# A change to a kernel

A Trainium2 kernel in raw Bass. Each change is traced through the code before it is run; then its result is given, and at the end why.

## The inputs

The reference program's inputs, by name, type and shape:

~~~text
L0_attn_a_x: float32 [2, 1024, 256]
L0_attn_a_Wq: float32 [256, 256]
L0_attn_a_Wk: float32 [256, 64]
L0_attn_a_Wv: float32 [256, 64]
L0_attn_a_Wo: float32 [256, 256]
L0_attn_a_b_out: float32 [256]
L0_attn_b_W_in: float32 [768, 256]
L0_attn_b_b_in: float32 [768]
L0_attn_b_W_out: float32 [256, 256]
L0_attn_b_b_out: float32 [256]
L0_ffn_Wr: float32 [256, 4]
L0_ffn_br: float32 [4]
L0_ffn_Wg: float32 [4, 256, 1024]
L0_ffn_Wu: float32 [4, 256, 1024]
L0_ffn_Wd: float32 [4, 1024, 256]
L1_attn_a_Wq: float32 [256, 256]
L1_attn_a_bq: float32 [256]
L1_attn_a_Wk: float32 [256, 256]
L1_attn_a_bk: float32 [256]
L1_attn_a_Wv: float32 [256, 256]
L1_attn_a_bv: float32 [256]
L1_attn_a_Wo: float32 [256, 256]
L1_attn_a_bo: float32 [256]
L1_attn_b_Wq: float32 [256, 256]
L1_attn_b_bq: float32 [256]
L1_attn_b_Wk: float32 [64, 256]
L1_attn_b_bk: float32 [64]
L1_attn_b_Wv: float32 [64, 256]
L1_attn_b_bv: float32 [64]
L1_attn_b_Wo: float32 [256, 256]
L1_attn_b_bo: float32 [256]
L1_ffn_gate_w: float32 [256, 8]
L1_ffn_w_gate: float32 [8, 256, 176]
L1_ffn_w_up: float32 [8, 256, 176]
L1_ffn_w_down: float32 [8, 176, 256]
L1_ffn_sw_gate: float32 [256, 352]
L1_ffn_sw_up: float32 [256, 352]
L1_ffn_sw_down: float32 [352, 256]
~~~

## The kernel

This version passes the check below. Parts that the changes do not touch are left out, as marked.

~~~python
from contextlib import ExitStack
import concourse.bass as bass
from concourse import mybir
ALU = mybir.AluOpType
ACT = mybir.ActivationFunctionType
AX_X = mybir.AxisListType.X
F32 = mybir.dt.float32
BF16 = mybir.dt.bfloat16
U32 = mybir.dt.uint32
P = 128
D = 256
FT = D // P
NB, SEQ = 2, 1024
NTOK = NB * SEQ
NT = NTOK // P
BT = SEQ // P
NG = NT // 4
LN_EPS = 1e-5
L1_TILES = 2 * NT + 8 - 1
RING = 3
# ... lines 21 to 28 stand in the diff
GROUPS = [(0,), (1,), (2, 3), (4,), (5,), (6,), (7,), (8,), (9,), (10, 11)]
MAX_STEPS = [(0, i, h) for i in range(4) for h in (0, 2)] + [(1, i, h) for i in range(4, 8) for h in range(GQ)]
SLOTS = 3
ST_BANK, ACC_BANK, TURN_BANK = 4, 6, 7
# ... lines 33 to 37 left out
class Core:
    def __init__(self, nc, ctx):
        self.nc, self.ctx, self.shared, self.counted = nc, ctx, {}, {}
        self.x = self.sb("x_res", [P, NT, D], F32)
        self.yn = self.sb("y_norm", [P, NT, D], F32)
        self.yt = self.sb("y_t", [P, FT, NTOK], F32)
        self.cx_pad = self.sb("ctx", [P, NT * D + D], F32)
        self.cx = self.cx_pad[:, 0:NT * D]
        self.stats = self.sb("ln_stats", [P, NT, 6], F32)
        self.mv = self.sb("ln_mv", [P, NT, 2], F32)
        self.rstd = self.sb("ln_rstd", [P, NT], F32)
        self.vareps = self.sb("ln_vareps", [P, NT], F32)
        self.mhalf = self.sb("minus_half", [P, NT], F32)
        self.half = self.sb("plus_half", [P, NT], F32)
        self.identf = self.sb("identf", [P, P], F32)
        self.identb = self.sb("identb", [P, P], BF16)
        self.region = {"w": self.sb("region_w", [P, 24576], F32), "a": self.sb("region_a", [P, 11450], F32)}
        self.psum = ctx.enter_context(nc.psum_tensor("psum", [P, 8, 512], F32))
        self.bank = [self.psum[:, i, :] for i in range(8)]
        self.sorted = nc.dram_tensor("sorted_rows", [L1_TILES * P, D], F32, kind="Internal").ap()
        self.results = nc.dram_tensor("result_rows", [L1_TILES * P, D], F32, kind="Internal").ap()
        self.zeros_out = self.sem("zeros_out")
    def sb(self, name, shape, dt):
        return self.ctx.enter_context(self.nc.sbuf_tensor(name, shape, dt))
    def sem(self, name):
        return self.ctx.enter_context(self.nc.semaphore(name))
# ... lines 64 to 67 left out
class Carve:
    def __init__(self, region, at=0):
        self.region, self.at = region, at
    def take(self, free, dt=F32, parts=P):
        n = 1
        for f in free:
            n *= f
        words = n if dt == F32 else (n + 1) // 2
        v = self.region[0:parts, self.at:self.at + words]
        self.at += words
        assert self.at <= self.region.shape[1], self.at
        if dt != F32:
            v = v.bitcast(dt)
        if len(free) == 2:
            v = v.rearrange("p (a b) -> p a b", a=free[0])
        if len(free) == 3:
            v = v.rearrange("p (a b c) -> p a b c", a=free[0], b=free[1])
        return v
# ... lines 86 to 88 left out
class Counted:
    def __init__(self, sem, base):
        self.sem, self.base = sem, base
    def at(self, n):
        return n + self.base if self.base else n
class Stage:
    def count(self, c, kind, **totals):
        counted = []
        for name, total in totals.items():
            key = f"{kind}_{name}"
            sem, base = c.counted.get(key) or (c.sem(key), 0)
            counted.append(Counted(sem, base))
            c.counted[key] = (sem, base + total)
        return counted
# ... lines 103 to 109 left out
class Start(Stage):
    def __init__(self, c, x, identf, identb):
        self.c, self.x_dram, self.identf, self.identb = c, x, identf, identb
        self.x_in = [c.sem(f"x_in{g}") for g in range(NG)]
        self.const_in = c.sem("const_in")
        self.consts = c.sem("consts_set")
        self.zeros = c.cx_pad[:, NT * D:NT * D + D]
    def sync(self, sp):
# ... lines 118 to 122 left out
        sp.dma_start(c.identb[:, :], self.identb).then_inc(self.const_in, 16)
# ... lines 124 to 138 left out
class LayerNorm(Stage):
    def __init__(self, c, k, before):
        self.c, self.k, self.before = c, k, before
        self.stat = c.shared_sem("ln_stat")
        self.aggr = c.shared_sem("ln_aggr")
        self.veps = c.shared_sem("ln_veps")
        self.rstd = c.shared_sem("ln_rstd")
        self.norm = c.shared_sem("ln_norm")
        self.turned = c.shared_sem("ln_turned")
        self.yt0 = c.shared_sem("ln_yt0")
        self.yt1 = c.shared_sem("ln_yt1")
# ... lines 150 to 154 left out
    def vector(self, dve):
# ... lines 156 to 162 left out
        def normalize(g):
            dve.wait_ge(self.rstd, NG * k + g + 1)
            for t in range(4 * g, 4 * g + 4):
                dve.tensor_scalar(c.yn[:, t, :], c.x[:, t, :], c.mv[:, t, 0:1], c.rstd[:, t:t + 1],
                                  ALU.subtract, ALU.mult).then_inc(self.norm, 1)
        def copies(g):
# ... lines 169 to 208 left out
class Project(Stage):
    def __init__(self, c, k, source, w, before):
        self.c, self.k, self.source, self.w, self.before = c, k, source, w, before
        self.turned = c.shared_sem("project_turned")
        self.ot0 = c.shared_sem("project_ot0")
        self.ot1 = c.shared_sem("project_ot1")
        self.prod = c.shared_sem("project_prod")
        self.added = c.shared_sem("project_added")
    def tensor(self, pe):
# ... lines 218 to 227 left out
        def multiply(g):
            pe.wait_ge(self.ot0, NG * k + g + 1)
            pe.wait_ge(self.ot1, NG * k + g + 1)
            for q in range(4):
# ... lines 232 to 237 left out
                mm.then_inc(self.prod, 1)
# ... lines 239 to 255 left out
    def finish_vector(self, dve, g):
# ... lines 257 to 259 left out
        for t in range(4 * g, 4 * g + 4):
            dve.wait_ge(self.prod, NT * k + t + 1)
            dve.tensor_tensor(c.x[:, t, :], c.bank[t % 4][:, 0:D], c.x[:, t, :], ALU.add).then_inc(self.added, 1)
        dve.wait_ge(self.added, NT * k + 4 * g + 4)
    def region_free(self, sp):
        sp.wait_ge(self.added, NT * (self.k + 1))
# ... lines 266 to 281 stand in the diff
        r = Carve(c.region["a"])
        self.wo = r.take([FT, D])
# ... lines 284 to 293 stand in the diff
        self.rden = r.take([4, GQ])
        yn, yt = Carve(c.yn.rearrange("p t d -> p (t d)")), Carve(c.yt[:, 0, :])
        self.qp_words = [at.take([GQ * SEQ // 2]) for at in (yn, yn, yt)]
        self.qp = [words.bitcast(BF16).rearrange("p (h t) -> p h t", h=GQ) for words in self.qp_words]
        both = r.at
        self.w = r.take([FT, 3 * P])
        self.cos = r.take([BT, hd])
        self.sin = r.take([BT, hd])
        self.bias = r.take([3 * P])
        cx = Carve(c.cx)
        self.rot = [cx.take([QK_COLS]) for _ in range(2)]
        self.rotb = [cx.take([QK_COLS]) for _ in range(2)]
        self.qk = [cx.take([QK_COLS]) for _ in range(4)]
        self.rest = [cx.take([512]) for _ in range(2)]
        self.parts = [r.take([3, 512], BF16) for _ in range(3)]
        r = Carve(c.region["a"], both)
# ... lines 310 to 324 stand in the diff
        self.m_in = [self.m_in0, self.m_in1]
    def all_parts_out(self, eng):
        for s in self.parts_out:
# ... lines 328 to 331 left out
    def every_unit(self, eng, unit, ahead=1):
        unit(0, 0, left=self.units - 1)
        rounds = (self.units - 1 - ahead) // SLOTS
        with eng.Fori(0, rounds) as k:
            for i in range(1, SLOTS + 1):
# ... lines 337 to 343 left out
    def turned_out(self, u, half):
        if half == 0:
            return u * 4 + 3
        return u * 4 + (4 if isinstance(u, int) and u == self.units - 1 else 6)
    def sync(self, sp):
        d, hd = self.dram, self.hd
        for dst, src in ((self.w, d["w"].rearrange("(f p) n -> p f n", p=P)),
                         (self.cos, d["tables"][0].rearrange("(t p) n -> p t n", p=P)),
                         (self.sin, d["tables"][1].rearrange("(t p) n -> p t n", p=P)),
                         (self.bias, d["bias"].partition_broadcast(P))):
            sp.dma_start(dst, src).then_inc(self.w_in.sem, 16)
        for dst, src in ((self.wo, d["wo"].rearrange("(f p) n -> p f n", p=P)),
# ... lines 356 to 374 stand in the diff
            b, at = divmod(512 * g, SEQ)
            rows = P if f < FT else QK_COLS - D
            if f < FT:
                dst = self.q_dram[:, b * D + P * f:b * D + P * f + P, at:at + 512]
            else:
                dst = self.k_dram[:, b * rows:b * rows + rows, at:at + 512]
            sp.wait_ge(self.part1.sem, self.part1.at(n + 1))
            sp.wait_ge(self.part2.sem, self.part2.at(n + 1))
            sp.wait_ge(self.part3.sem, self.part3.at(n + 1))
            sp.dma_start(dst.rearrange("a f t -> f a t"), self.parts[n % 3][0:rows, :, :])\
# ... lines 385 to 403 stand in the diff
                self.side_loads.pop(0)(sp)
        self.every_unit(sp, unit, ahead=2)
        if self.late_loads:
            sp.wait_ge(self.pv.sem, self.pv.at(self.units * len(COLS)))
        for late in self.late_loads:
            late(sp)
    def gpsimd(self, pool):
        c, hd = self.c, self.hd
# ... lines 412 to 428 stand in the diff
        v_flat = self.v.rearrange("p u b d -> p (u b d)")
        def copy_v(u, slot):
# ... lines 431 to 441 stand in the diff
                    pool.wait_ge(self.exp.sem, self.exp.at(u * len(STEPS) + (s + 1)))
                    pool.nop(nofuse=True)
# ... lines 444 to 452 stand in the diff
        heads = QK_COLS // hd
        by_head = lambda z: z.rearrange("p (n d) -> p n d", d=hd)
        dve.wait_ge(self.w_in.sem, self.w_in.at(64))
        if hd != 8:
            dve.tensor_tensor(self.cos, self.cos, self.sin, ALU.add).then_inc(self.rotm.sem, 1)
        def rotate(t):
# ... lines 459 to 465 left out
            dve.wait_ge(self.prod.sem, self.prod.at(t + 1))
# ... lines 467 to 470 left out
            if hd == 8:
                h = hd // 2
                dve.tensor_tensor(aa, z, cos, ALU.mult).then_inc(self.rotm.sem, 1)
                dve.tensor_tensor(bb[:, :, 0:h], z[:, :, h:hd], over(self.sin[:, bt, 0:h], 1, heads),
                                  ALU.mult).then_inc(self.rotm.sem, 1)
                dve.tensor_tensor(bb[:, :, h:hd], z[:, :, 0:h], over(self.sin[:, bt, h:hd], 1, heads),
                                  ALU.mult).then_inc(self.rotm.sem, 1)
                dve.tensor_copy(v, zv).then_inc(self.v_done.sem, 1)
                dve.wait_ge(self.rotm.sem, self.rotm.at(3 * t + 3))
                dve.tensor_tensor(out, aa, bb, ALU.add).then_inc(self.qk_done.sem, 1)
            else:
                dve.tensor_tensor(aa, z, by_head(self.bias[:, 0:QK_COLS]), ALU.add).then_inc(self.rotm.sem, 1)
                dve.tensor_tensor(v, zv, by_head(self.bias[:, QK_COLS:3 * P]), ALU.add).then_inc(self.v_done.sem, 1)
                dve.wait_ge(self.rotm.sem, self.rotm.at(t + 2))
                dve.tensor_tensor(out, aa, cos, ALU.mult).then_inc(self.qk_done.sem, 1)
# ... lines 486 to 488 left out
        def cut_first(n):
            z, parts, rest = of(n)
# ... lines 491 to 493 left out
            dve.tensor_tensor(rest, z, parts[:, 0, :], ALU.subtract).then_inc(self.rest_done.sem, 1)
        def cut_second(n):
            z, parts, rest = of(n)
            dve.wait_ge(self.part2.sem, self.part2.at(n + 1))
            dve.tensor_tensor(parts[:, 2, :], rest, parts[:, 1, :], ALU.subtract).then_inc(self.part3.sem, 1)
# ... lines 499 to 508 left out
        def maxima(u, k0, k1):
            for k in range(k0, k1):
                half, i, h = MAX_STEPS[k]
# ... lines 512 to 536 stand in the diff
                dve.wait_ge(self.m_in[half].sem, self.m_in[half].at(u * 16))
            dve.tensor_copy(self.mrows[half][0:3 * GQ, :],
                            c.bank[TURN_BANK][0:3 * GQ, 0:256].bitcast(BF16)).then_inc(self.m_chain.sem, 1)
        def normalize(u, half):
            z = c.bank[TURN_BANK].rearrange("p (i h e) -> p i h e", i=4, e=32)
            at = u * (GQ * hd) + (u // self.nkv) * (BT * D - D) + 4 * half * D
            dst = c.cx_pad[:, bass.ds(at, 4 * D)].rearrange("p (i n) -> p i n", i=4)[:, :, 0:GQ * hd]
            dve.wait_ge(self.tb.sem, self.tb.at(self.turned_out(u, half)))
            dve.reciprocal(self.rden, z[:, :, :, hd]).then_inc(self.den.sem, 1)
            dve.wait_ge(self.den.sem, self.den.at(u * 2 + half + 1))
            dve.tensor_tensor(dst.rearrange("p i (h d) -> p i h d", d=hd), z[:, :, :, 0:hd],
                              over(self.rden, 3, hd), ALU.mult).then_inc(self.drained.sem, 1)
        def unit(u, slot, left):
# ... lines 550 to 556 stand in the diff
            if left:
                maxima(u + 1, 2, 4)
# ... lines 559 to 575 stand in the diff
        dve.wait_ge(self.biased.sem, self.biased.at(NT))
    def scalar(self, act):
        c = self.c
        def first(n):
# ... lines 580 to 597 left out
        def acc_out(u, half):
            act.wait_ge(self.pv.sem, self.pv.at(u * len(COLS) + (len(COLS) if half else 4)))
# ... lines 600 to 602 left out
        def unit(u, slot, left):
            first = isinstance(u, int) and u == 0
            for s, (i, j, col) in enumerate(STEPS):
                act.wait_ge(self.st.sem, self.st.at(u * len(STEPS) + s + 1))
                if not (first and col < P_RING):
                    act.wait_ge(self.pv.sem, self.pv.at(u * len(COLS) + (col + 1 - P_RING)))
# ... lines 609 to 617 left out
    def tensor(self, pe):
        c, hd = self.c, self.hd
        pe.wait_ge(self.w_in.sem, self.w_in.at(64))
# ... lines 621 to 632 left out
        for g in range(NG):
            self.ln.ready(pe, g)
            for t in range(4 * g, 4 * g + 4):
                if t >= 4:
                    pe.wait_ge(self.rotm.sem, self.rotm.at(3 * (t - 3) if hd == 8 else t - 2))
# ... lines 638 to 640 left out
                                   start=(f == 0), stop=(f == FT - 1))
                mm.then_inc(self.prod.sem, 1)
            if g:
                turn(g - 1)
# ... lines 645 to 674 stand in the diff
                pe.wait_ge(self.drained.sem, self.drained.at(u * 2 - 1))
            for i in range(4):
                mm = pe.transpose(c.bank[TURN_BANK].bitcast(BF16)[:, P * i:P * i + P], self.mparts[half][:, i, :],
                                  c.identb[:, :])
            mm.then_inc(self.tb.sem, 1)
        def turn_out(u, half):
            pe.wait_ge(self.acc_out.sem, self.acc_out.at(u * 2 + half + 1))
            if half and not (isinstance(u, int) and u == self.units - 1):
                pe.wait_ge(self.m_chain.sem, self.m_chain.at(u * 2 + 4))
            elif half:
                pe.wait_ge(self.drained.sem, self.drained.at(u * 2 + 1))
            elif isinstance(u, int) and u == 0:
                pe.wait_ge(self.m_chain.sem, self.m_chain.at(2))
# ... lines 688 to 693 left out
        def scores(u, s, slot, first):
            i, j, col = STEPS[s]
            if s == 0 or s == 10:
                rows_in = self.m_in[0 if s == 0 else 1]
                pe.wait_ge(rows_in.sem, rows_in.at((u + 1) * 16))
# ... lines 699 to 706 stand in the diff
            for col in group:
                half, j = COLS[col]
                if col == 0:
                    pe.wait_ge(self.vp_in.sem, self.vp_in.at(u + 1))
                if col == 4 or (col == 0 and not first):
# ... lines 712 to 715 left out
                lo = max(j - 4 * half, 0)
                for h in range(GQ):
                    mm = pe.matmul(c.bank[ACC_BANK][32 * h:32 * h + 32, P * lo:512], self.vp[slot][:, j, :],
                                   self.p[col % P_RING][:, h, lo:4, :], start=(j == 0), stop=(j == 4 * half + 3))
                mm.then_inc(self.pv.sem, 1)
        def maxima_at(s, first, left):
            if first:
                steps = [(0, k) for k in range(12, len(MAX_STEPS))] + [(1, k) for k in range(len(MAX_STEPS))]
                lo, hi = (2 * i if i < 8 else 16 + -(-(i - 8) * 5 // 7) for i in (s, s + 1))
                return steps[lo:hi]
            if not left or s not in MAX_AT or MAX_AT.index(s) >= len(MAX_STEPS):
                return []
            return [(1, MAX_AT.index(s))]
        def unit(u, slot, left):
# ... lines 730 to 745 stand in the diff
                    elif not first:
                        values(u - 1, VALUES_AT[s], (slot - 1) % SLOTS, False)
        for k in range(8):
            max_scores(0, k, 0)
        pe.wait_ge(self.rest_done.sem, self.rest_done.at(3 * NG))
        turn_max(0, 0)
        for k in range(8, 12):
            max_scores(0, k, 0)
        self.every_unit(pe, unit)
        values(self.units - 1, GROUPS[-1], (self.units - 1) % SLOTS, False)
        turn_out(self.units - 1, 1)
    def source(self, t, f):
        return self.c.cx[:, D * t + P * f:D * t + P * f + P]
    def finished(self, pe, g):
        if g == 0:
            pe.wait_ge(self.drained.sem, self.drained.at(2 * self.units))
class Routing(Stage):
    def __init__(self, c, kind, ln, experts, top, w, bias, const, carve, **more):
        self.c, self.ln, self.e, self.top, self.dram_w, self.dram_b = c, ln, experts, top, w, bias
# ... lines 765 to 775 left out
        self.z, self.pr, self.left, self.eq, self.place = t(), t(), t(), t(), t()
# ... lines 777 to 800 left out
    def sync(self, sp):
        sp.dma_start(self.w, self.dram_w.rearrange("(f p) e -> p f e", p=P)).then_inc(self.w_in.sem, 16)
        if self.dram_b is not None:
            sp.dma_start(self.b, self.dram_b.partition_broadcast(P)).then_inc(self.w_in.sem, 16)
        q = self.const
        for dst, src in ((self.lower, q["lower"]), (self.ones, q["ones"]),
                         (self.edges, q["edges"].partition_broadcast(P)),
                         (self.numbers, q["numbers"][0:self.tiles].partition_broadcast(P))):
            sp.dma_start(dst, src).then_inc(self.const_in.sem, 16)
    def w_loaded(self, eng):
        eng.wait_ge(self.w_in.sem, self.w_in.at(32 if self.dram_b is not None else 16))
# ... lines 812 to 814 left out
    def tensor(self, pe):
# ... lines 816 to 822 left out
        mm.then_inc(self.prod.sem, 1)
# ... lines 824 to 826 left out
        mm.then_inc(self.prod.sem, 1)
    def scalar(self, act):
        act.wait_ge(self.prod.sem, self.prod.at(1))
# ... lines 830 to 836 left out
    def choose(self, dve):
# ... lines 838 to 842 left out
        dve.wait_ge(self.prod.sem, self.prod.at(2))
# ... lines 844 to 849 left out
        dve.tensor_tensor(self.z, self.z, wide(self.s), ALU.subtract).then_inc(self.shifted.sem, 1)
# ... lines 851 to 855 left out
        left = self.pr
        for k in range(self.top):
# ... lines 858 to 863 left out
            if k + 1 < self.top:
# ... lines 865 to 867 left out
                left = self.left
# ... lines 869 to 872 left out
    def count_before(self, pe):
        e, before = self.e, self.c.bank[3]
        pe.wait_ge(self.const_in.sem, self.const_in.at(64))
        pe.wait_ge(self.hits.sem, self.hits.at(1))
        pe.matmul(before[:, 0:NT * e], self.lower, self.hitb.rearrange("p t e -> p (t e)"), start=True, stop=False,
                  skip_group_check=True)
        pe.matmul(before[:, NT * e:NT * e + e], self.ones, self.hitb[:, NT - 1, :], start=False, stop=False,
                  skip_group_check=True)
# ... lines 881 to 887 left out
        before = self.c.bank[3][:, 0:e * (NT + 1)].rearrange("p (t e) -> p t e", e=e)
# ... lines 889 to 926 left out
    def finish_vector(self, dve, g):
        c = self.c
        dve.wait_ge(self.gathered[g].sem, self.gathered[g].at(64 * self.top))
        for k, done in enumerate(self.added):
            for t in range(4 * g, 4 * g + 4):
                dve.scalar_tensor_tensor(out=c.x[:, t, :], in0=self.back[k][:, t, :], scalar=self.weight[k][:, t:t + 1],
                                         in1=c.x[:, t, :], op0=ALU.mult, op1=ALU.add).then_inc(done.sem, 1)
            dve.wait_ge(done.sem, done.at(4 * g + 4))
    def done(self, eng, g):
# ... lines 936 to 938 left out
class Routed(Routing):
    def __init__(self, c, ln, experts, weights, w, bias, const, carve):
        tiles = NT + experts - 1
        super().__init__(
            c, "routed", ln, experts, 1, w, bias, const, carve, y_in=16 * tiles, y_turned=tiles, y_set=tiles,
            gprod=2 * tiles, uprod=2 * tiles, silu=2 * tiles, h_done=2 * tiles, h_turned=2 * tiles, ht0=tiles,
            ht1=tiles, down=tiles, o_set=tiles, o_out=16 * tiles, gathered0=64, gathered1=64, gathered2=64,
            gathered3=64, added=NT)
        (self.y_in, self.y_turned, self.y_set, self.gprod, self.uprod, self.silu, self.h_done, self.h_turned,
         self.ht0, self.ht1, self.down, self.o_set, self.o_out, *gathered, added) = self.more
        self.gathered, self.added, self.back = gathered, [added], [c.yn]
        self.weights, self.hidden = weights, weights.hidden // experts
        self.wg, self.wu = weights.wg, weights.wu
        self.wd = weights.wd.rearrange("p j d -> p (j d)")
        assert self.hidden == 1024
        r = carve
        self.y = r.take([D])
        self.yt = r.take([FT, P])
        self.g = r.take([self.hidden])
        self.h = r.take([self.hidden])
        self.ht = r.take([self.hidden // P, P])
        self.o = r.take([D])
# ... lines 961 to 965 left out
    def sync(self, sp):
# ... lines 967 to 969 left out
        def load(k):
            sp.dma_start(self.y, c.sorted[bass.ds(k * P, P), :]).then_inc(self.y_in.sem, 16)
        def store(k):
            sp.wait_ge(self.o_set.sem, self.o_set.at(k + 1))
            sp.dma_start(c.results[bass.ds(k * P, P), :], self.o).then_inc(self.o_out.sem, 16)
# ... lines 975 to 1087 left out
class TopTwo(Routing):
    def __init__(self, c, ln, experts, weights, w, const, carve):
# ... lines 1090 to 1106 left out
        take = lambda free: [r.take(free) for _ in range(RING)]
# ... lines 1108 to 1152 left out
        for slot in self.o_out:
            eng.wait_ge(slot.sem, slot.at(16 * (self.tiles // RING)))
    def shared_steps(self, groups, up, down):
        m = self.weights.shared_tiles
        lo, hi = groups[0] * m, groups[-1] * m + m
# ... lines 1158 to 1162 left out
    def tensor(self, pe):
# ... lines 1164 to 1178 left out
        def shared_down(n):
# ... lines 1180 to 1184 left out
            for q in range(4):
                mm = pe.matmul(c.bank[4 + q // 2][:, D * (q % 2):D * (q % 2) + D], self.sh[n % 3][0:m, P * q:P * q + P],
                               w.sd[0:m, j, :], start=(j == 0 and q % 2 == 0), stop=(j == w.shared_tiles - 1),
                               skip_group_check=True)
# ... lines 1189 to 1307 left out
class KeyedSum(Stage):
    def __init__(self, c, name, ln, w, bias, cos, sin, wo, bias_out):
        self.c, self.ln = c, ln
        self.dram = (w, bias, cos, sin, wo, bias_out)
        r = Carve(c.region["a"])
        self.w = r.take([FT, 3 * D])
        self.bias = r.take([3 * D])
        self.cos = r.take([BT, P])
        self.sin = r.take([BT, P])
        self.wo = r.take([FT, D])
        self.bias_out = r.take([D])
        self.k = r.take([NT, D])
        self.ta = [r.take([2, P]) for _ in range(2)]
        self.tb = [r.take([2, P]) for _ in range(2)]
        self.ws = [r.take([FT, D]) for _ in range(NB)]
        self.ones = r.take([1])
        self.ss = r.take([NT])
        self.norm = r.take([NT])
        self.rnorm = r.take([NT])
        (self.w_in, self.prod, self.lin, self.v_done, self.cosm, self.sinm, self.rot, self.square, self.root,
         self.floor, self.rec, self.kv, self.sums, self.scaled, self.xy, self.biased, self.one) = (
            c.sem(f"{name}_{n}") for n in
            "w_in prod lin v_done cosm sinm rot square root floor rec kv sums scaled xy biased one".split())
    def sync(self, sp):
        w, bias, cos, sin, wo, bias_out = self.dram
        for dst, src in ((self.w, w.rearrange("(f p) n -> p f n", p=P)), (self.bias, bias.partition_broadcast(P)),
                         (self.cos, cos.rearrange("(t p) n -> p t n", p=P)),
                         (self.sin, sin.rearrange("(t p) n -> p t n", p=P)),
                         (self.wo, wo.rearrange("(f p) n -> p f n", p=P)),
                         (self.bias_out, bias_out.partition_broadcast(P))):
# ... lines 1338 to 1446 left out
class LinearAttention(Stage):
    HEAD = 16
    EPS = 1e-6
    def __init__(self, c, name, ln, wq, wkv, bq, bkv, wo, bo, decay, block, member, at):
        self.c, self.ln = c, ln
        self.dram = (wq, wkv, bq, bkv, wo, bo, decay, block, member)
        r = Carve(c.region["a"])
        self.wq = r.take([FT, D])
        self.wkv = r.take([FT, 2 * D])
        self.wo = r.take([FT, D])
        self.bq = r.take([FT])
        self.bkv = r.take([2 * D])
        self.bo = r.take([D])
        self.decay = r.take([BT])
        self.block = r.take([P])
        self.member = r.take([P // self.HEAD])
        self.kt = [r.take([D]) for _ in range(2)]
        self.nh = P // self.HEAD
        self.bd = [r.take([FT, P + self.nh]) for _ in range(NB)]
        self.den = [r.take([FT, self.nh]) for _ in range(2)]
        self.rden = [r.take([FT, self.nh]) for _ in range(2)]
        self.k = r.take([NT, D])
        r = Carve(c.region["w"], at)
        self.v = r.take([NT, FT, P + 1])
        self.qt = r.take([FT, NTOK])
        (self.w_in, self.qprod, self.q_done, self.kvprod, self.k_lin, self.v_done, self.k_done, self.one,
         self.sums, self.bd_done, self.outp, self.dn, self.rc, self.rd, self.o_done, self.biased) = (
            c.sem(f"{name}_{n}") for n in
            "w_in qprod q_done kvprod k_lin v_done k_done one sums bd_done outp dn rc rd o_done biased".split())
    def sync(self, sp):
        wq, wkv, bq, bkv, wo, bo, decay, block, member = self.dram
        for dst, src in ((self.wq, wq.rearrange("(f p) n -> p f n", p=P)),
# ... lines 1479 to 1482 left out
            sp.dma_start(dst, src).then_inc(self.w_in, 16)
    W_IN = 9 * 16
    def gpsimd(self, pool):
        c = self.c
        pool.wait_ge(self.w_in, self.W_IN)
# ... lines 1488 to 1491 left out
    def tensor(self, pe):
        c, nh = self.c, self.nh
        pe.wait_ge(self.w_in, self.W_IN)
# ... lines 1495 to 1529 left out
    def scalar(self, act):
        c = self.c
        act.wait_ge(self.w_in, self.W_IN)
        for g in range(NG):
            for o in range(FT):
                act.wait_ge(self.qprod, FT * g + o + 1)
                act.activation(self.qt[:, o, 512 * g:512 * g + 512], c.bank[o][:, :], ACT.Relu,
                               bias=self.bq[:, o:o + 1]).then_inc(self.q_done, 1)
    def vector(self, dve):
        c, nh = self.c, self.nh
        dve.wait_ge(self.w_in, self.W_IN)
        halves = lambda z: z.rearrange("p (f e) -> p f e", f=FT)
        for t in range(NT):
# ... lines 1543 to 1550 left out
            dve.tensor_scalar(self.k[:, t, :], self.kt[t % 2], 0.0, self.decay[:, t % BT:t % BT + 1], ALU.max,
                              ALU.mult).then_inc(self.k_done, 1)
        for b in range(NB):
            dve.wait_ge(self.sums, b + 1)
            for f in range(FT):
                z = c.bank[4 + b][:, D * f:D * f + P + 1]
                dve.tensor_tensor(self.bd[b][:, f, 0:P], z[:, 0:P], self.block, ALU.mult).then_inc(self.bd_done, 1)
                dve.tensor_scalar(self.bd[b][:, f, P:P + nh], self.member, z[:, P:P + 1], None,
                                  ALU.mult).then_inc(self.bd_done, 1)
        for t in range(NT):
# ... lines 1561 to 1564 left out
            dve.tensor_scalar(den, z[:, :, P:P + nh], decay, self.EPS, ALU.mult, ALU.add).then_inc(self.dn, 1)
# ... lines 1566 to 1568 left out
            dve.tensor_scalar(den, rden, decay, None, ALU.mult).then_inc(self.rd, 1)
            dve.wait_ge(self.rd, t + 1)
            dve.tensor_tensor(c.cx[:, D * t:D * t + D].rearrange("p (f h e) -> p f h e", f=FT, h=nh),
                              z[:, :, 0:P].rearrange("p f (h e) -> p f h e", h=nh), over(den, 3, self.HEAD),
                              ALU.mult).then_inc(self.o_done, 1)
# ... lines 1574 to 1578 left out
class Weights(Stage):
    def __init__(self, c, name, wg, wu, wd, hidden):
        self.c, self.hidden, self.dram = c, hidden, (wg, wu, wd)
        r = Carve(c.region["w"])
        self.nj = hidden // P
        self.wg, self.wu, self.wd = r.take([FT, hidden]), r.take([FT, hidden]), r.take([self.nj, D])
        self.end = r.at
        self.loaded = c.sem(name + "_loaded")
# ... lines 1587 to 1589 left out
    def loads(self):
        wg, wu, wd = self.dram
        return [lambda sp, dst=dst, src=src: sp.dma_start(dst, src).then_inc(self.loaded, 16)
# ... lines 1593 to 1597 left out
class SharedWeights(Stage):
    def __init__(self, c, name, wgu, wd, sg, su, sd):
        self.ln = None
        self.c, self.dram = c, (wgu, wd, sg, su, sd)
        self.experts, self.hidden, self.shared = wd.shape[0], wd.shape[1], sd.shape[0]
        self.shared_tiles = -(-self.shared // P)
        r = Carve(c.region["w"])
        self.wgu = r.take([FT, self.experts * 2 * self.hidden])
        self.wd0, self.wd1 = r.take([self.experts * D]), r.take([self.experts * D])
        self.sg, self.su, self.sd = r.take([FT, self.shared]), r.take([FT, self.shared]), r.take([self.shared_tiles, D])
        self.end = r.at
        self.loaded = c.sem(name + "_loaded")
        self.padded = c.sem(name + "_padded")
# ... lines 1611 to 1615 left out
    def sync(self, sp):
# ... lines 1617 to 1620 left out
        rest = self.hidden - P
        by_expert = lambda v: v.rearrange("p (e d) -> p e d", d=D)
        for dst, src in ((self.sg, sg.rearrange("(f p) n -> p f n", p=P)), (self.su, su.rearrange("(f p) n -> p f n", p=P)),
# ... lines 1624 to 1630 left out
            sp.dma_start(dst, src).then_inc(self.loaded, 16)
    def wait(self, eng):
        eng.wait_ge(self.loaded, 16 * 7)
class After(Stage):
    def __init__(self, stage):
        self.stage = stage
    def sync(self, sp):
        self.stage.region_free(sp)
class Finish(Stage):
    def __init__(self, c, out, before):
        self.c, self.out, self.before, self.out_done = c, out, before, c.sem("out_done")
# ... lines 1642 to 1653 left out
def build(nc, t, out):
    with ExitStack() as ctx:
# ... lines 1656 to 1670 left out
            p = Project(c, counts["project"], mixer.source, w, mixer.finished)
            counts["project"] += 1
            stages.append(p)
            last[0] = p
# ... lines 1675 to 1681 stand in the diff
            ln = begin(name)
            m = TopTwo(c, ln, n, weights, t[w], t, Carve(c.region["a"]))
            stages.append(m)
            last[0] = m
        def routed(name, weights, n, w, bias):
            ln = begin(name)
            m = Routed(c, ln, n, weights, t[w], t[bias], t, Carve(c.region["a"]))
# ... lines 1689 to 1720 left out
        def _(sp):
# ... lines 1722 to 1724 left out
        def _(pool):
# ... lines 1726 to 1728 left out
        def _(act):
# ... lines 1730 to 1732 left out
        def _(pe):
# ... lines 1734 to 1736 left out
        def _(dve):
# ... lines 1738 to 1804 left out
~~~

## The check

Each version is built for the chip and then run in the instruction-level simulator with its race detector on. The run must end, and the outputs must be finite and agree with the reference within bounds. A version can fail by a data race, a semaphore race, a deadlock, NaN or inf, wrong values, a read of memory that it has not written, or a refusal by the build. The simulator fills memory that was never written with NaN and refuses most reads of bytes that still belong to an earlier tile.

## Change 1, to the kernel above

~~~diff
--- before.py
+++ after.py
@@ -21,8 +21,6 @@
 GQ = 4
 QK_COLS = D + D // GQ
 NEG = -1e30
-KROWS = 96
-SROWS = KROWS + 3
 COLS = [(half, j) for half in range(2) for j in range(4 * half + 4)]
 STEPS = [(i, j, c) for c, (half, j) in enumerate(COLS) for i in range(max(j, 4 * half), 4 * half + 4)]
 LAST_STEP = [max(s for s, step in enumerate(STEPS) if step[2] == c) for c in range(len(COLS))]
@@ -266,16 +264,19 @@
     def done(self, eng, g):
         eng.wait_ge(self.added, NT * self.k + 4 * g + 4)
 class Attention(Stage):
-    def __init__(self, c, name, ln, hd, w, wo, tables, bias, bias_out, mask_q, side_loads, late_loads):
+    def __init__(self, c, name, ln, hd, w, wo, tables, bias, bias_out, mask_q, identb, side_loads, late_loads):
         self.c, self.ln, self.hd = c, ln, hd
         self.nkv = D // GQ // hd
         self.units = NB * self.nkv
         self.scale = float(hd) ** -0.5
         self.side_loads, self.late_loads = side_loads, late_loads
-        self.dram = dict(w=w, wo=wo, tables=tables, bias=bias, bias_out=bias_out, mq=mask_q)
-        pairs = [(a, b) for a in range(3) for b in range(3)]
-        self.terms = pairs if hd == 8 else [(a, b) for a, b in pairs if a + b <= 2]
-        assert len(self.terms) * hd <= KROWS
+        self.dram = dict(w=w, wo=wo, tables=tables, bias=bias, bias_out=bias_out, mq=mask_q, identb=identb)
+        self.terms = [(a, b) for a in range(3) for b in range(3) if a + b <= 2]
+        self.krows = len(self.terms) * hd
+        self.srows = self.krows + 3
+        self.max_at = 64 if self.srows <= 64 else 0
+        self.copies = (0, 64) if self.max_at else (0,)
+        assert self.srows <= P
         nc = c.nc
         self.q_dram = nc.dram_tensor(name + "_q", [3, NB * D, SEQ], BF16, kind="Internal").ap()
         self.k_dram = nc.dram_tensor(name + "_k", [3, NB * D // GQ, SEQ], BF16, kind="Internal").ap()
@@ -284,10 +285,11 @@
         self.v = r.take([self.units, BT, hd])
         self.bias_out = r.take([D])
         self.mq = r.take([P], BF16)
+        self.mq_low = r.take([P], BF16)
+        self.ident_low = r.take([P], BF16)
         self.kp = [r.take([SEQ], BF16) for _ in range(SLOTS)]
         self.vp = [r.take([BT, 32]) for _ in range(SLOTS)]
         self.mparts = [r.take([4, P], BF16) for _ in range(2)]
-        self.mx = [r.take([4, GQ]) for _ in range(2)]
         self.mneg = [r.take([4, GQ]) for _ in range(2)]
         self.mrest = [r.take([4, GQ]) for _ in range(2)]
         self.mrows = [r.take([512], BF16) for _ in range(2)]
@@ -310,15 +312,17 @@
         self.acc = r.take([512])
         r = Carve(c.region["w"], P_AT)
         self.p = [r.take([GQ, 4, P]) for _ in range(P_RING)]
-        u, n = self.units, len(self.terms)
+        u = self.units
+        self.slot_pads = 3 if self.max_at else 5
         (self.w_in, self.wo_in, self.q_in, self.k_in, self.prod, self.rotm, self.qk_done, self.v_done,
          self.turned, self.part1, self.rest_done, self.part2, self.part3, self.parts_out0, self.parts_out1, self.parts_out2,
          self.pads, self.vp_in, self.max_prod, self.max_done, self.m_neg, self.m_chain, self.m_in0, self.m_in1,
          self.st, self.exp, self.masked, self.pv, self.acc_out, self.tb, self.den, self.drained, self.biased) = \
-            self.count(c, "attn", w_in=64, wo_in=48, q_in=16 * n * u, k_in=48 * u, prod=NT, rotm=3 * NT if hd == 8 else NT + 1,
+            self.count(c, "attn", w_in=64, wo_in=16 * (5 if self.max_at else 3),
+            q_in=16 * len(self.terms) * len(self.copies) * u, k_in=48 * len(self.copies) * u, prod=NT, rotm=3 * NT if hd == 8 else NT + 1,
             qk_done=NT, v_done=NT, turned=3 * NG, part1=3 * NG, rest_done=3 * NG, part2=3 * NG, part3=3 * NG,
-            parts_out0=16 * NG, parts_out1=16 * NG, parts_out2=16 * NG, pads=2 + 5 * SLOTS, vp_in=u, max_prod=len(MAX_STEPS) * u,
-            max_done=len(MAX_STEPS) * u, m_neg=10 * u, m_chain=2 * u, m_in0=16 * u, m_in1=16 * u,
+            parts_out0=16 * NG, parts_out1=16 * NG, parts_out2=16 * NG, pads=2 + self.slot_pads * SLOTS, vp_in=u, max_prod=len(MAX_STEPS) * u,
+            max_done=len(MAX_STEPS) * u, m_neg=8 * u, m_chain=2 * u, m_in0=16 * u, m_in1=16 * u,
             st=len(STEPS) * u, exp=len(STEPS) * u, masked=BT * u, pv=len(COLS) * u, acc_out=2 * u, tb=4 * u, den=2 * u,
             drained=2 * u, biased=NT)
         self.parts_out = [self.parts_out0, self.parts_out1, self.parts_out2]
@@ -356,19 +360,24 @@
                          (self.bias_out, d["bias_out"].partition_broadcast(P)),
                          (self.mq, d["mq"])):
             sp.dma_start(dst, src).then_inc(self.wo_in.sem, 16)
+        if self.max_at:
+            sp.dma_start(self.mq_low[64:P], d["mq"][0:64, :]).then_inc(self.wo_in.sem, 16)
+            sp.dma_start(self.ident_low[64:P], d["identb"][0:64, :]).then_inc(self.wo_in.sem, 16)
         def load(u, slot):
-            for n, (a, b) in enumerate(self.terms):
-                src = self.q_dram[a, bass.ds(u * (GQ * hd), GQ * hd), :].rearrange("(h d) t -> d h t", d=hd)
-                sp.dma_start(self.qp[slot][hd * n:hd * n + hd, :, :], src).then_inc(self.q_in.sem, 16)
-            row = 0
-            for a in range(3):
-                n = sum(1 for term in self.terms if term[0] == a)
-                sp.dma_start(self.kp[slot][row:row + hd * n, :], self.k_dram[0:n, bass.ds(u * hd, hd), :])\
-                    .then_inc(self.k_in.sem, 16)
-                row += hd * n
+            for at in self.copies:
+                row = at
+                for a in range(3):
+                    n = sum(1 for term in self.terms if term[0] == a)
+                    q = self.q_dram[a, bass.ds(u * (GQ * hd), GQ * hd), :].rearrange("(h d) t -> d h t", d=hd)
+                    for m in range(n):
+                        sp.dma_start(self.qp[slot][row + hd * m:row + hd * m + hd, :, :], q)\
+                            .then_inc(self.q_in.sem, 16)
+                    sp.dma_start(self.kp[slot][row:row + hd * n, :], self.k_dram[0:n, bass.ds(u * hd, hd), :])\
+                        .then_inc(self.k_in.sem, 16)
+                    row += hd * n
         def load_max(u, half, slot):
             sp.wait_ge(self.m_chain.sem, self.m_chain.at(u * 2 + half + 1))
-            sp.dma_start(self.qp[slot][KROWS:SROWS, :, 512 * half:512 * half + 512],
+            sp.dma_start(self.qp[slot][self.krows:self.srows, :, 512 * half:512 * half + 512],
                          self.mrows[half][0:3 * GQ, :]).then_inc(self.m_in[half].sem, 16)
         for n in range(3 * NG):
             g, f = divmod(n, 3)
@@ -385,19 +394,19 @@
                 .then_inc(self.parts_out[n % 3].sem, 16)
             if n == 3 * NG // NB - 1:
                 self.first_parts_out(sp)
-                sp.wait_ge(self.pads.sem, self.pads.at(2 + 5 * 2))
+                sp.wait_ge(self.pads.sem, self.pads.at(2 + self.slot_pads * 2))
                 load(0, 0)
-        sp.wait_ge(self.q_in.sem, self.q_in.at(16 * len(self.terms)))
-        sp.wait_ge(self.k_in.sem, self.k_in.at(48))
+        sp.wait_ge(self.q_in.sem, self.q_in.at(16 * len(self.terms) * len(self.copies)))
+        sp.wait_ge(self.k_in.sem, self.k_in.at(48 * len(self.copies)))
         load(1, 1)
         load_max(0, 0, 0)
         self.all_parts_out(sp)
-        sp.wait_ge(self.pads.sem, self.pads.at(2 + 5 * SLOTS))
+        sp.wait_ge(self.pads.sem, self.pads.at(2 + self.slot_pads * SLOTS))
         def unit(u, slot, left):
+            load_max(u, 1, slot)
             if left > 1:
                 sp.wait_ge(self.max_prod.sem, self.max_prod.at((u + 1) * len(MAX_STEPS) + 1))
                 load(u + 2, (slot + 2) % SLOTS)
-            load_max(u, 1, slot)
             if left:
                 load_max(u + 1, 0, (slot + 1) % SLOTS)
             if isinstance(u, int) and self.side_loads:
@@ -412,17 +421,20 @@
         self.ln.ready(pool, NG - 1)
         pads = [(parts, 0.0) for parts in self.mparts]
         for slot in range(SLOTS):
-            pads += [(self.vp[slot], 0.0), (self.vp[slot][:, :, hd:hd + 1], 1.0),
-                     (self.kp[slot][64:KROWS, :], 0.0), (self.kp[slot][KROWS:SROWS, :], 1.0),
-                     (self.qp_words[slot][64:SROWS, :], 0.0)]
+            pads += [(self.vp[slot], 0.0), (self.vp[slot][:, :, hd:hd + 1], 1.0)]
+            if self.max_at:
+                pads += [(self.kp[slot][32:64, :], 1.0)]
+            else:
+                pads += [(self.kp[slot][64:self.krows, :], 0.0), (self.kp[slot][self.krows:self.srows, :], 1.0),
+                         (self.qp_words[slot][64:self.srows, :], 0.0)]
         for n, (rows, value) in enumerate(pads):
-            if n == 12:
+            if n == 2 + self.slot_pads * 2:
                 pool.wait_ge(self.prod.sem, self.prod.at(NT))
             if n:
                 pool.wait_ge(self.pads.sem, self.pads.at(n))
             pool.memset(rows, value).then_inc(self.pads.sem, 1)
         pool.wait_ge(self.pads.sem, self.pads.at(len(pads)))
-        pool.wait_ge(self.wo_in.sem, self.wo_in.at(48))
+        pool.wait_ge(self.wo_in.sem, self.wo_in.at(16 * (5 if self.max_at else 3)))
         for t in range(NT):
             self.ln.normed(pool, t)
             pool.tensor_tensor(c.x[:, t, :], c.x[:, t, :], self.bias_out, ALU.add).then_inc(self.biased.sem, 1)
@@ -431,11 +443,25 @@
             pool.tensor_copy(self.vp[slot][:, :, 0:hd],
                              v_flat[:, bass.ds(u * (BT * hd), BT * hd)].rearrange("p (b d) -> p b d", d=hd))\
                 .then_inc(self.vp_in.sem, 1)
+        def split_max(u, half):
+            neg, rest = self.mneg[half], self.mrest[half]
+            part = [self.mparts[half][:, :, GQ * i:GQ * i + GQ] for i in range(3)]
+            done = u * 8 + 4 * half
+            pool.wait_ge(self.max_done.sem, self.max_done.at(u * len(MAX_STEPS) + (8 if half == 0 else len(MAX_STEPS))))
+            if not (isinstance(u, int) and u == 0):
+                pool.wait_ge(self.m_chain.sem, self.m_chain.at(u * 2 + half - 1))
+            pool.nop(nofuse=True)
+            pool.tensor_copy(part[0], neg).then_inc(self.m_neg.sem, 1)
+            pool.wait_ge(self.m_neg.sem, self.m_neg.at(done + 1))
+            pool.tensor_tensor(rest, neg, part[0], ALU.subtract).then_inc(self.m_neg.sem, 1)
+            pool.wait_ge(self.m_neg.sem, self.m_neg.at(done + 2))
+            pool.nop(nofuse=True)
+            pool.tensor_copy(part[1], rest).then_inc(self.m_neg.sem, 1)
+            pool.wait_ge(self.m_neg.sem, self.m_neg.at(done + 3))
+            pool.tensor_tensor(part[2], rest, part[1], ALU.subtract).then_inc(self.m_neg.sem, 1)
+            pool.wait_ge(self.m_neg.sem, self.m_neg.at(done + 4))
         def unit(u, slot, left):
-            if left:
-                if not (isinstance(u, int) and u == 0):
-                    pool.wait_ge(self.pv.sem, self.pv.at(u * len(COLS)))
-                copy_v(u + 1, (slot + 1) % SLOTS)
+            first = isinstance(u, int) and u == 0
             for s, (i, j, col) in enumerate(STEPS):
                 if i == j:
                     p = self.p[col % P_RING][:, :, i % 4, :]
@@ -444,9 +470,19 @@
                     pool.affine_select(p, p, pattern=[[0, GQ], [1, P]],
                                        channel_multiplier=-1, base=0, compare_op=ALU.is_ge, fill=0.0)\
                         .then_inc(self.masked.sem, 1)
+                if s == 0 and first:
+                    split_max(0, 1)
+                if s == 9 and left:
+                    if not first:
+                        pool.wait_ge(self.pv.sem, self.pv.at(u * len(COLS) - (len(COLS) - 1)))
+                    copy_v(u + 1, (slot + 1) % SLOTS)
+                    split_max(u + 1, 0)
+            if left:
+                split_max(u + 1, 1)
         pool.wait_ge(self.v_done.sem, self.v_done.at(NT))
-        pool.wait_ge(self.pads.sem, self.pads.at(2 + 5 * SLOTS))
+        pool.wait_ge(self.pads.sem, self.pads.at(2 + self.slot_pads * SLOTS))
         copy_v(0, 0)
+        split_max(0, 0)
         self.every_unit(pool, unit)
     def vector(self, dve):
         c, hd = self.c, self.hd
@@ -512,25 +548,13 @@
                 n = (i + 1) * P
                 both = c.psum[:, 2 * (k % 2):2 * (k % 2) + 2, :]
                 if half == 0:
-                    src, dst = both[:, :, 0:n], self.mx[0][:, i, h:h + 2]
+                    src, dst = both[:, :, 0:n], self.mneg[0][:, i, h:h + 2]
                 else:
-                    src, dst = both.rearrange("p a b -> p (a b)")[:, 0:n], self.mx[1][:, i - 4, h:h + 1]
+                    src, dst = both.rearrange("p a b -> p (a b)")[:, 0:n], self.mneg[1][:, i - 4, h:h + 1]
                 dve.wait_ge(self.max_prod.sem, self.max_prod.at(u * len(MAX_STEPS) + k + 1))
-                dve.tensor_reduce(dst, src, AX_X, ALU.max).then_inc(self.max_done.sem, 1)
-        def split_max(u, half):
-            neg, rest = self.mneg[half], self.mrest[half]
-            part = [self.mparts[half][:, :, GQ * i:GQ * i + GQ] for i in range(3)]
-            done = u * 10 + 5 * half
-            dve.wait_ge(self.max_done.sem, self.max_done.at(u * len(MAX_STEPS) + (8 if half == 0 else len(MAX_STEPS))))
-            dve.tensor_scalar(neg, self.mx[half], -1.0, None, ALU.mult).then_inc(self.m_neg.sem, 1)
-            dve.wait_ge(self.m_neg.sem, self.m_neg.at(done + 1))
-            dve.tensor_copy(part[0], neg).then_inc(self.m_neg.sem, 1)
-            dve.wait_ge(self.m_neg.sem, self.m_neg.at(done + 2))
-            dve.tensor_tensor(rest, neg, part[0], ALU.subtract).then_inc(self.m_neg.sem, 1)
-            dve.wait_ge(self.m_neg.sem, self.m_neg.at(done + 3))
-            dve.tensor_copy(part[1], rest).then_inc(self.m_neg.sem, 1)
-            dve.wait_ge(self.m_neg.sem, self.m_neg.at(done + 4))
-            dve.tensor_tensor(part[2], rest, part[1], ALU.subtract).then_inc(self.m_neg.sem, 1)
+                if k in (0, 8) and not (isinstance(u, int) and u == 0):
+                    dve.wait_ge(self.m_neg.sem, self.m_neg.at(u * 8 - (4 if k == 0 else 0)))
+                dve.tensor_reduce(dst, src, AX_X, ALU.max, negate=True).then_inc(self.max_done.sem, 1)
         def rows_out(u, half):
             dve.wait_ge(self.tb.sem, self.tb.at(self.turned_max(u, half)))
             if not (isinstance(u, int) and u == 0):
@@ -550,7 +574,6 @@
             first = isinstance(u, int) and u == 0
             if first:
                 maxima(0, 8, len(MAX_STEPS))
-                split_max(0, 1)
             if left:
                 maxima(u + 1, 0, 2)
             rows_out(u, 1)
@@ -559,17 +582,13 @@
             if not first:
                 normalize(u - 1, 1)
             if left:
-                maxima(u + 1, 4, 8)
-                split_max(u + 1, 0)
-                maxima(u + 1, 8, 10)
+                maxima(u + 1, 4, 11)
             normalize(u, 0)
             if left:
-                maxima(u + 1, 10, 11)
+                maxima(u + 1, 11, 15)
                 rows_out(u + 1, 0)
-                maxima(u + 1, 11, len(MAX_STEPS))
-                split_max(u + 1, 1)
+                maxima(u + 1, 15, len(MAX_STEPS))
         maxima(0, 0, 8)
-        split_max(0, 0)
         rows_out(0, 0)
         self.every_unit(dve, unit)
         normalize(self.units - 1, 1)
@@ -645,30 +664,36 @@
         turn(NG - 1)
         pe.wait_ge(self.v_done.sem, self.v_done.at(NT))
         pe.wait_ge(self.rotm.sem, self.rotm.at(3 * NT if hd == 8 else NT + 1))
-        pe.wait_ge(self.wo_in.sem, self.wo_in.at(48))
+        pe.wait_ge(self.wo_in.sem, self.wo_in.at(16 * (5 if self.max_at else 3)))
         def max_scores(u, k, slot):
             half, i, h = MAX_STEPS[k]
             qp, kp = self.qp[slot], self.kp[slot]
             if k == 0:
-                pe.wait_ge(self.q_in.sem, self.q_in.at((u + 1) * (16 * len(self.terms))))
-                pe.wait_ge(self.k_in.sem, self.k_in.at((u + 1) * 48))
+                pe.wait_ge(self.q_in.sem, self.q_in.at((u + 1) * (16 * len(self.terms) * len(self.copies))))
+                pe.wait_ge(self.k_in.sem, self.k_in.at((u + 1) * (48 * len(self.copies))))
             if not (isinstance(u, int) and u == 0 and k < 2):
                 pe.wait_ge(self.max_done.sem, self.max_done.at(u * len(MAX_STEPS) + (k - 1)))
+            lo_row, hi_row = self.max_at, self.max_at + self.krows
             for b in range(2):
                 bank = c.bank[2 * (k % 2) + b]
                 head = h + b if half == 0 else h
-                q = qp[0:KROWS, head, P * i:P * i + P]
+                q = qp[lo_row:hi_row, head, P * i:P * i + P]
                 lo = 512 * b * half
                 n = min(512, (i + 1) * P - lo)
                 diag = half == 0 or b == 1
-                mm = pe.matmul(bank[:, 0:n], q, kp[0:KROWS, lo:lo + n], start=True, stop=not diag,
+                mm = pe.matmul(bank[:, 0:n], q, kp[lo_row:hi_row, lo:lo + n], start=True, stop=not diag,
                                skip_group_check=True)
-                if diag:
+                if diag and self.max_at:
+                    pe.matmul(bank[:, n - P:n], self.ident_low[64:P], self.mq_low[64:P], start=False, stop=False,
+                              skip_group_check=True)
+                    mm = pe.matmul(bank[:, n - 64:n], c.identb[64:P, :], self.mq[64:P, 64:P], start=False, stop=True,
+                                   skip_group_check=True)
+                elif diag:
                     mm = pe.matmul(bank[:, n - P:n], c.identb[:, :], self.mq, start=False, stop=True,
                                    skip_group_check=True)
             mm.then_inc(self.max_prod.sem, 1)
         def turn_max(u, half):
-            pe.wait_ge(self.m_neg.sem, self.m_neg.at(u * 10 + (5 * half + 5)))
+            pe.wait_ge(self.m_neg.sem, self.m_neg.at(u * 8 + (4 * half + 4)))
             if half:
                 pe.wait_ge(self.m_chain.sem, self.m_chain.at(u * 2 + 1))
             elif not (isinstance(u, int) and u == 0):
@@ -699,8 +724,8 @@
             if not (first and s < 2):
                 pe.wait_ge(self.exp.sem, self.exp.at(u * len(STEPS) + (s - 1)))
             bank = c.bank[ST_BANK + s % 2]
-            mm = pe.matmul(bank[:, :], self.kp[slot][0:SROWS, P * j:P * j + P],
-                           self.qp[slot][0:SROWS, :, P * i:P * i + P],
+            mm = pe.matmul(bank[:, :], self.kp[slot][0:self.srows, P * j:P * j + P],
+                           self.qp[slot][0:self.srows, :, P * i:P * i + P],
                            start=True, stop=True)
             mm.then_inc(self.st.sem, 1)
         def values(u, group, slot, first):
@@ -730,16 +755,16 @@
             first = isinstance(u, int) and u == 0
             for s in range(len(STEPS)):
                 scores(u, s, slot, first)
-                if s == (8 if first else 2):
+                for unit_ahead, k in maxima_at(s, first, left):
+                    max_scores(u + unit_ahead, k, (slot + unit_ahead) % SLOTS)
+                if s == (7 if first else 2):
                     turn_max(u, 1)
                 if s == 6 and not first:
                     turn_out(u - 1, 1)
-                if s == 15:
+                if s == 16:
                     turn_out(u, 0)
-                if s == (18 if first else 17) and left:
+                if s == 20 and left:
                     turn_max(u + 1, 0)
-                for unit_ahead, k in maxima_at(s, first, left):
-                    max_scores(u + unit_ahead, k, (slot + unit_ahead) % SLOTS)
                 if s in VALUES_AT:
                     if s >= LAG:
                         values(u, VALUES_AT[s], slot, first)
@@ -1675,7 +1700,7 @@
         def attention(name, hd, w, wo, tables, bias, bias_out, side_loads=(), late_loads=()):
             ln = begin(name)
             a = Attention(c, name, ln, hd, t[w], t[wo], (t[tables + "_cos"], t[tables + "_sin"]), t[bias], t[bias_out],
-                          t["mask_q"], side_loads, late_loads)
+                          t["mask_q"], t["identb"], side_loads, late_loads)
             stages.append(a)
             project(name, a, lambda tt, f: a.wo[:, f, :])
         def top_two(name, weights, n, w):
~~~

### Trace

1. The diff, hunk by hunk.
- Constants: `KROWS`, `SROWS` go.
- `__init__`: six terms for both head sizes; `krows`, `srows`, `max_at`, `copies`; DRAM `identb`.
- Carve: `mq_low`, `ident_low` added, `mx` removed.
- Totals: `wo_in`, `q_in`, `k_in`, `pads`, `m_neg`.
- Sync: two low loads, duplicate q/k loads, `load_max` rows, `load_max(u, 1)` first in the unit.
- Pool: new pads, `copy_v` moved to s 9, `split_max` arrives from the vector queue.
- Vector: negated `tensor_reduce` into `mneg`, new `m_neg` waits, regrouped maxima.
- Tensor: max scores on rows from `max_at`, split mask product, new positions 7, 16, 20, and max scores ahead of the turns.
- `attention` passes `t["identb"]`.

2. Rows. For hd 8, `krows` = 6*8 = 48, `srows` = 51, `max_at` = 64, `copies` = (0, 64). For hd 16, `krows` = 96, `srows` = 99, `copies` = (0,), as before. Each copy writes rows in order a = 0, 1, 2 with n = 3, 2, 1: q part a against k parts 0..n-1. These are the six pairs in order, filling 0..47 and 64..111. Dropped pairs have a+b >= 3, negligible, and hd 16 already omitted them.

3. Are rows 48..50 written before the scores read `[0:self.srows]`? In `kp`, `(self.kp[slot][32:64, :], 1.0)` sets them, and the loads overwrite only 32..47, after their `pads` wait. In `qp`, `load_max` writes `krows:srows`, awaited through `m_in`. Rows 51..63 and 112..127 are never read. Every byte has a writer.

4. Pads: hd 8 has 2+3*3 = 11. `load(0,0)` and `load(1,1)` follow pads 8, covering slots 0 and 1. Slot 2's `qp` lies in `yt`, still being read by the projection. Pool waits `prod` at NT before pad index 8, and `load(2,2)` follows pads 11, so the overwrite is ordered. Slots 0 and 1 in `yn` follow pads 8, hence `ln.ready(pool, NG - 1)`.

5. Counts. Per unit on hd 8, `q_in` rises 6*2*16 = 192 and `k_in` 3*2*16 = 96, matching waits and totals. Could two loads in flight satisfy one wait? `load(1,1)` follows 192 and 96. `load(u+2)` follows `max_prod` at 24(u+1)+1, and `max_scores(u+1, 0)` has already awaited load u+1. No mix. `wo_in` = 5*16 = 80 in both waits.

6. Region a words: 512+1024+256+64*3+1536+768+512+32+32+512+16 = 5392 at `both`. Adding w 768, cos and sin 256 (hd 16), bias 384 and parts 2304 gives 9104, below 11450.

7. Mask product. The first matmul uses `ident_low[64:P]` = identity rows 0..63 with mask rows 0..63, all 128 columns. The second uses rows 64..127 on `bank[:, n - 64:n]`. Is the omitted quadrant zero? Queries 64..127 may see keys 0..63, so yes. All operands start at partition 64, K 48 or 64. Different row tiles writing one bank would collide, as the Trainium skill's PSUM page says; here all three matmuls of a max bank use rows 64..127, while the scores on rows 0..50 use banks 4 and 5. `start=True` on the first sets the bits of columns 0..n-1, so the later two add.

8. `split_max` on Pool reads `mneg` and writes `mparts` and `mrest`, all SBUF, so the GpSimd ban on PSUM is not touched. Each step waits for its predecessor: done+1, +2, +3, +4. Order is (0,0), (0,1), (1,0), (1,1)..., matching `done = u * 8 + 4 * half`. `turn_max` waits 8u+4*half+4.

9. WAR on `mneg`: vector waits at k 0 for 8u-4, the end of `split_max(u-1, 0)`, and at k 8 for 8u, the end of `split_max(u-1, 1)`. WAR on `mparts`: Pool waits `m_chain` at 2u+half-1, exactly `rows_out(u-1, half)`, which follows the transpose. Both close. `negate=True` gives minus the maximum if it acts on the result; the Trainium skill does not say.

10. First unit, deadlock? PE issues (0,12)..(0,23) at s 0..5, (1,0),(1,1) at s 6, (1,2),(1,3) at s 7, then `turn_max(0,1)`. (1,3) needs `max_done` 26; vector has done `maxima(0,8,24)` and `maxima(1,0,2)` by then. Its k 0 wait is `m_neg` 4, met by `split_max(0,0)`. Pool reaches `split_max(0,1)` after the s 0 mask and needs `max_done` 24. It closes.

11. Later in unit 0: k 4 at s 8, 5 at 9, 6 at 10, 7 at 12, 8 at 13, 9 at 15, 10 at 16, then `turn_out(0,0)`. Vector does `normalize(0,0)` after k 10. k 11 at s 17 and 12 at s 19 need at most k 10. k 13 at s 20 needs k 11, which follows the normalize. Then `turn_max(1,0)` needs `m_neg` 12; Pool gets there at s 9 once `max_done` is 32. `rows_out(1,0)` sits behind k 14, issued at s 22. k 17 needs k 15, behind that row copy, and comes after s 20. No cycle.

12. Middle unit: `MAX_AT` is left out, but the passing order bounds it. Old `turn_max` at 17 needed k 7 and, through `drained`, k 9 issued before it; the old row copy ahead of k 11 forces entry 13 to be at least 17. So new k 13 comes after turn-out at 16, and entry 17 is at least 21, after 20. At s 2 at most k 0..2 have been issued, needing only the first vector pair. k 10 must be issued by s 20 and entry 6 must not be s 6, since k 6 needs k 4 behind `normalize(u-1,1)`. Neither is provable from printed lines; a spread of 24 entries over 36 steps meets both.

13. Pool blocked at s 9: masks for s 0, 4, 7, 9 are already out, and the next diagonal is s 26. k 7 was issued by s 16, so no value product starves. `split_max(u+1,1)` comes after the s 35 mask.

14. `copy_v(u+1)` reuses the slot of u-2. Its wait, 12u-11 = 12(u-1)+1, implies every product of u-2. For u = 1 it is 1, soon met.

15. Sync: `load_max(u,1)` needs `m_chain` 2u+2, from `turn_max(u,1)` at s 2, which needs from Sync nothing later than load u+1 and `load_max(u,0)`, issued in unit u-1. `load(u+2)` overwrites the slot of u-1; `max_scores(u+1,0)` was issued after all scores of u-1, and matmuls complete in program order per the Trainium skill's TensorE page. The turn order on `tb` remains 3, 4, 5, 6, 7, so `turned_out` still matches.

16. Forecast: no fault follows from the printed lines. The riskiest new access is vector overwriting `mneg` while Pool splits it, closed by `dve.wait_ge(self.m_neg.sem, ...)` at k 0 and 8. What remains open is the unseen `MAX_AT` against the moved turns, a possible deadlock only, and the builder's `negate`. A pass is the likelier result.

Verdict before the run: it passes the check (chance of passing: 80 in 100).

### Result

The version passed the check. It also gave the right result on a Trainium2 chip.

## Why change 1 passed

A near version deadlocked:

~~~text
DeadlockException: Deadlock detected!
simulate(): machine quiescent with 39 timeline(s) still parked — deadlock:
  core 0 I-1028: parked on SemWait { wait: SyncWait { sync_type: semaphore, id: 143, ant_name: Some("attn_exp"), wait_mode: sem_ge_imm, wait_value: Some(10), wait_reg: None }, receive_overhead_ns: 8 }
  core 0 I-14868: parked on SemWait { wait: SyncWait { sync_type: semaphore, id: 147, ant_name: Some("attn_tb"), wait_mode: sem_ge_imm, wait_value: Some(2), wait_reg: None }, receive_overhead_ns: 7 }
[cut]
~~~

From that version to this one:

~~~diff
--- before.py
+++ after.py
@@ -583,10 +583,10 @@
                 normalize(u - 1, 1)
             if left:
-                maxima(u + 1, 4, 10)
+                maxima(u + 1, 4, 11)
             normalize(u, 0)
             if left:
-                maxima(u + 1, 10, 11)
+                maxima(u + 1, 11, 15)
                 rows_out(u + 1, 0)
-                maxima(u + 1, 11, len(MAX_STEPS))
+                maxima(u + 1, 15, len(MAX_STEPS))
         maxima(0, 0, 8)
         rows_out(0, 0)
@@ -758,5 +758,5 @@
                 for unit_ahead, k in maxima_at(s, first, left):
                     max_scores(u + unit_ahead, k, (slot + unit_ahead) % SLOTS)
-                if s == (9 if first else 2):
+                if s == (7 if first else 2):
                     turn_max(u, 1)
                 if s == 6 and not first:
~~~

The tightest place is PE program order in the first unit. `maxima_at` gives (1,0) and (1,1) at s 6, (1,2) and (1,3) at s 7, and (1,4) at s 8. `max_scores(1, 4)` waits for `max_done` 24 + 3 = 27, so it needs the reduction of k 2. On the vector queue that reduction stands behind `rows_out(u, 1)`, which waits for the turn from `turn_max(0, 1)`. `if s == (7 if first else 2):` puts that turn ahead of (1,4); (1,3) needs only 26.

The near version turned at s 9, behind (1,4), which closes the cycle. The message fits. `attn_tb` 2 is likely vector in `rows_out(0, 1)`. `attn_exp` 10 is likely Pool before the s 9 mask, since PE issued scores only through s 8. The PE wait itself is in the cut part.

The other hunk guards a second place (not run alone). In the near version's vector order k 11 follows `rows_out(u + 1, 0)`. (1,13) at s 20 waits for k 11, yet stands before `turn_max(u + 1, 0)` in the same step. `maxima(u + 1, 11, 15)` puts k 11 to k 14 ahead of the row copy.

The rule, a wait must not precede on its own queue the work that satisfies it, comes from the code.

The trace in hindsight. The forecast was right. Step 10 decided it: (1,3) needs `max_done` 26, then comes the turn. It did not spell out that (1,4) would need 27. Step 11 closed the other place with (1,13) and k 11.

Step 15 is false in one detail: "from `turn_max(u,1)` at s 2". In unit 0 the turn is at s 7, and load 1 is issued before the units, not "in unit u-1"; the order still holds. The other counts recheck, including 5392 and 9104 words.

Step 12 rested on the left-out `MAX_AT` and a guess about its spread. Step 9 left `negate=True` open. The simulator pass and the right chip result settle both for this kernel.

To carry over. When transposes or reductions are moved in hand-ordered engine queues, compute for each max product ahead of a turn the exact `max_done` count it waits for, and check that this reduction does not stand behind the consumer of that turn. Do it separately for the first unit, whose schedule differs.
